# A change to a kernel

A Trainium2 kernel in raw Bass. Each change is traced through the code before it is run; then its result is given, and at the end why.

## The inputs

The reference program's inputs, by name, type and shape:

~~~text
L0_attn_x: float32 [8, 256, 128]
L0_attn_Wqkv: float32 [128, 384]
L0_attn_bqkv: float32 [384]
L0_attn_Wout: float32 [128, 128]
L0_attn_bout: float32 [128]
L0_attn_omega: float32 [2, 16, 8, 32]
L0_attn_quad_nodes: float32 [2]
L0_attn_quad_weights: float32 [2]
L0_ffn_wqkv: float32 [2, 128, 1536]
L0_ffn_q_scale: float32 [2, 64]
L0_ffn_k_scale: float32 [2, 64]
L0_ffn_wo: float32 [2, 512, 128]
L0_ffn_ln_g: float32 [2, 128]
L0_ffn_ln_b: float32 [2, 128]
L0_ffn_w1: float32 [2, 128, 682]
L0_ffn_b1: float32 [2, 682]
L0_ffn_w2: float32 [2, 341, 128]
L0_ffn_b2: float32 [2, 128]
~~~

## The kernel

This version passes the check below. Parts that the changes do not touch are left out, as marked.

~~~python
from contextlib import ExitStack
import concourse.bass as bass
import numpy as np
from concourse import mybir
P = 128
F32 = mybir.dt.float32
BF16 = mybir.dt.bfloat16
ALU = mybir.AluOpType
ACT = mybir.ActivationFunctionType
AXX = mybir.AxisListType.X
BATCH, SEQ, CH = 8, 256, 128
TILES = BATCH * SEQ // P
UPS = SEQ // P
DEPTH = 2
A_HEADS, A_DIM, A_M, A_R = 16, 8, 32, 2
A_FEAT = A_R * A_M
PAIRS = A_HEADS // 2
QUAD = 32
GH = P // QUAD
GROUPS = A_HEADS // GH
CLIP = 20.0
HEADS, DIM, WIN = 8, 64, 64
INNER = HEADS * DIM
HP = HEADS // 2
QK_SCALE = -8.0
KEYS = 2 * WIN
VCOL = DIM + 1
MASKED = 1e30
HID = CH * 4 * 2 // 3
HCH = -(-HID // P)
HLAST = HID - (HCH - 1) * P
EPS = 1e-5
# ... lines 33 to 38 left out
    power = (t - SEQ // 2) / np.float32(WIN // 2)
# ... lines 40 to 48 left out
    seen = (k <= q) & (q <= k + WIN)
    mask = np.where(seen, 0.0, MASKED)
    first = np.where(seen & (k >= WIN), 0.0, MASKED)
# ... lines 52 to 62 left out
def build(nc, x, Wqkv, bqkv, Wout, bout, omega, nodes, weights, wqkv, q_scale, k_scale, wo, ln_g, ln_b,
          w1, b1, w2, b2, c_rot_cos, c_rot_sin, c_masks, c_ident, c_causal, c_owner, c_node, out):
    with ExitStack() as ctx:
        def sb(name, shape, dt=F32):
            return ctx.enter_context(nc.sbuf_tensor(name, shape, dt))
        def sem(name):
            return ctx.enter_context(nc.semaphore(name))
        x1 = sb("x1", [P, TILES, CH])
        xc = sb("xc", [P, TILES, CH])
        ident = sb("ident", [P, P])
# ... lines 73 to 91 left out
        power = sb("power", [P, 4])
# ... lines 93 to 119 left out
        b_wo = sb("b_wo", [P, HP, CH])
# ... lines 121 to 123 left out
        hT = sb("hT", [P, WIN + SEQ + 1])
        b_x = sb("b_x", [P, CH])
# ... lines 126 to 133 left out
        b_v = sb("b_v", [P, UPS, HEADS, VCOL])
        b_vb = sb("b_vb", [P, UPS, HEADS, VCOL])
# ... lines 136 to 139 left out
        b_o = sb("b_o", [P, HEADS, DIM])
        b_oT = sb("b_oT", [P, HP, P])
# ... lines 142 to 159 left out
        wide = [ctx.enter_context(nc.psum_tensor(f"wide{i}", [P, 1024], F32)) for i in range(3)]
        bank = [ctx.enter_context(nc.psum_tensor(f"bank{i}", [P, 512], F32)) for i in range(2)]
# ... lines 162 to 211 left out
        xc_ready = sem("xc_ready")
# ... lines 213 to 215 left out
        b_rn_ready = sem("b_rn_ready")
# ... lines 217 to 221 left out
        hT_ps = sem("hT_ps")
        hT_sb = sem("hT_sb")
        qk_ps = sem("qk_ps")
        sq_sb = sem("sq_sb")
        v_ps = sem("v_ps")
        v_sb = sem("v_sb")
        vb_sb = sem("vb_sb")
# ... lines 229 to 237 left out
        o_ready = sem("o_ready")
        oT_ps = sem("oT_ps")
        oT_sb = sem("oT_sb")
        wo_ps = sem("wo_ps")
        attn_added = sem("attn_added")
# ... lines 243 to 261 left out
        FIRST_LOADS = 6
        X_LOADS = 2
        CONST_LOADS = 10 + 2 * DEPTH
        ATTN_LOADS = 2
        FFN_LOADS = 13
        TABLE_OPS = 3 * UPS * DEPTH
        ZEROED = 5
        B_SET = ZEROED + 2
        PARTS = 4
        STEPS_B = TILES
        STEPS_C = BATCH
        block = ctx.enter_context(nc.Block())
        def xt(buf, b, u=0, n=1):
            return buf[:, bass.ds(b * UPS + u, n), :]
        def flat(t):
            return t.rearrange("p a c -> p (a c)")
        def one(buf, b, u):
            return flat(xt(buf, b, u))
# ... lines 280 to 329 left out
        def _(pool):
            G = nc.gpsimd
# ... lines 332 to 334 left out
            def inverse_root(out, x):
                shape = list(out.shape)
                G.tensor_tensor(x, x, power[:, 2:3].broadcast_to(shape), ALU.add)
                pool.drain()
                return G.tensor_tensor(out, x, power[:, 0:1].broadcast_to(shape), ALU.pow)
            def copied(out, x, b):
                if isinstance(b, int):
                    return G.tensor_tensor(out, x, power[:, 3:4].unsqueeze(2).broadcast_to(list(out.shape)), ALU.add)
                return G.tensor_copy(out, x)
            def inverse_norm(out, x):
                G.tensor_tensor(out, x, power[:, 0:1].broadcast_to(list(out.shape)), ALU.pow)
                pool.drain()
                return G.tensor_scalar(out, out, 1e12, None, ALU.min)
            def a_rstds(i, g):
                pool.wait_ge(a_var[i], g + 1)
                inverse_root(rstd[:, i], st2[:, i, :, 1]).then_inc(a_rstd[i], 1)
            def a_head_norms(g):
                pool.wait_ge(a_ss_ready, g + 1)
                inverse_norm(a_rn[:], a_ss[:]).then_inc(a_rn_ready, 1)
            def a_step(g, front, back, back2):
                if back2:
                    a_rstds(1, g - 2)
                if front:
                    a_head_norms(g + 1)
                if back:
                    a_rstds(0, g - 1)
            def x_rstds(i, tiles):
                pool.wait_ge(x_var, i + 1)
                inverse_root(x_rstd[:, tiles], x_st2[:, tiles, 1]).then_inc(x_rstd_ready, 1)
# ... lines 364 to 367 left out
            for buf in (a_kz, a_vz):
                G.memset(buf[:], 0.0).then_inc(a_zeroed, 1)
            pool.wait_ge(a_zeroed, 2)
            G.memset(a_vz[:, :, :, A_DIM:A_DIM + 1], 1.0).then_inc(a_zeroed, 1)
            x_rstds(1, slice(UPS, TILES))
# ... lines 373 to 375 left out
            for buf in (b_v, b_vb):
                G.memset(buf[:], 1.0).then_inc(zeroed, 1)
            pool.wait_ge(const_loaded, CONST_LOADS * 16)
            for l in range(DEPTH):
                for u in range(UPS):
                    at = l * UPS + u
                    G.tensor_tensor(t_cos[:, at], rot_cos[:, u], qk_scale[:, l], ALU.mult).then_inc(tables_ready, 1)
                    for half in range(2):
                        here = slice(half * DIM // 2, (half + 1) * DIM // 2)
# ... lines 385 to 394 left out
            with pool.Fori(0, DEPTH) as l:
                pool.wait_ge(xc_ready, l * STEPS_C + 1)
                def taken(m, b, u):
                    pool.wait_ge(hT_ps, m)
                    copied(b_x[:].unsqueeze(1), xt(xc, b, u), b).then_inc(bx_ready, 1)
                def head_norms(m):
                    pool.wait_ge(b_ss_ready, m + 1)
                    inverse_norm(b_rn[:], b_ss[:]).then_inc(b_rn_ready, 1)
                m0 = l * STEPS_B
                copied(b_x[:].unsqueeze(1), xt(xc, 0, 0), 0).then_inc(bx_ready, 1)
                taken(m0 + 1, 0, 1)
                head_norms(m0)
                head_norms(m0 + 1)
                with pool.Fori(0, BATCH - 1) as b:
                    for u in range(UPS):
                        m = m0 + b * UPS + u
                        pool.wait_ge(xc_ready, l * STEPS_C + b + 2)
                        taken(m + 2, b + 1, u)
                        head_norms(m + 2)
                def stream_out(b):
                    copied(c_x[:], xt(xc, b, 0, UPS), b).then_inc(cx_ready, 1)
                    pool.drain()
                    G.tensor_tensor(xt(xc, b, 0, UPS), c_x[:], c_b2[:].unsqueeze(1).broadcast_to([P, UPS, CH]),
                                    ALU.add).then_inc(xb_ready, 1)
                def rstds(m):
                    pool.wait_ge(c_var, m + 1)
                    inverse_root(c_rstd[:], c_st2[:, :, 1]).then_inc(c_rstd_ready, 1)
                def c_read(m):
                    pool.wait_ge(fT_ps, m)
                    pool.wait_ge(xb_ready, m)
                m1 = l * STEPS_C
                pool.wait_ge(ffn_w_loaded, (l + 1) * (FFN_LOADS * 16))
                pool.wait_ge(attn_added, l * STEPS_B + 3 * UPS)
                stream_out(0)
                c_read(m1 + 1)
# ... lines 430 to 435 left out
                with pool.Fori(0, BATCH - 3) as b:
                    pool.wait_ge(attn_added, l * STEPS_B + b * UPS + 4 * UPS)
                    c_read(m1 + b + 3)
                    stream_out(b + 3)
                    rstds(m1 + b + 3)
            for f in range(PARTS + 1):
                if f < PARTS:
                    here = slice(f * TILES // PARTS, (f + 1) * TILES // PARTS)
                    pool.wait_ge(f_var, f + 1)
                    inverse_root(f_rstd[:, here], f_st2[:, here, 1]).then_inc(f_rstd_ready, 1)
                if f >= 1:
                    here = slice((f - 1) * TILES // PARTS, f * TILES // PARTS)
                    pool.wait_ge(f_normed, f)
                    G.tensor_tensor(f_y[:, here, :], f_y[:, here, :], x1[:, here, :], ALU.add).then_inc(f_ready, 1)
        @block.scalar
        def _(act):
            def copy(dst, src):
                return nc.scalar.activation(dst, src, ACT.Copy)
            def same(dst, src):
                return nc.scalar.activation(dst, src, ACT.Identity)
            act.wait_ge(quad_logs_in, 1)
            nc.scalar.activation(quad_t[:, 1], quad_t[:, 0], ACT.Ln).then_inc(quad_logs, 1)
            def a_squares(g):
                act.wait_ge(aqk_sb, (g + 1) * UPS)
                nc.scalar.activation(a_sq[:], a_qk[:], ACT.Square).then_inc(asq_sb, 1)
            def a_qkT_out(g):
                act.wait_ge(aqkT_ps, g + 1)
                copy(a_qkT[:], bank[0][:].rearrange("p (a t) -> p a t", a=2)).then_inc(aqkT_sb, 1)
            def a_pair_exp(g, p):
                act.wait_ge(feat_ps, g * PAIRS + p + 1)
                at = p % 2 * 512
                nc.scalar.activation(a_exp[:, p % 2], wide[0][:, at:at + 512].rearrange("p (a t) -> p a t", a=2),
                                     ACT.Exp, bias=feat_bias[:, 0:1]).then_inc(feat_exp, 1)
            def a_pair_off(g, p):
                act.wait_ge(aS_ps, g * PAIRS + p + 1)
                copy(a_S[:, p % 4, :, SEQ:SEQ + P],
                     wide[1][:, 512:512 + SEQ].rearrange("p (h t) -> p h t", t=P)).then_inc(aS_off, 1)
            def a_values(g):
                for u in range(UPS):
                    copy(a_vz[:, u, :, 0:A_DIM],
                         a_v[:, u].rearrange("p (h d) -> p h d", d=A_DIM)).then_inc(vz_ready, 1)
            def a_step(g, front, pairs, back):
                for k in range(PAIRS):
# ... lines 479 to 491 left out
                    if k == 2 and back:
                        act.wait_ge(av_done, g)
                        if pairs:
                            act.wait_ge(av_sb, (g + 1) * UPS)
                            a_values(g)
                        copy(a_oT[:], wide[2][:].rearrange("p (g t) -> p g t", t=SEQ)).then_inc(aoT_sb, 1)
                    if k == 6 and front:
                        a_qkT_out(g + 1)
            act.wait_ge(xnT_ps, 1)
            copy(xnT[:], bank[0][:, 0:SEQ].rearrange("p (u t) -> p u t", u=UPS)).then_inc(xnT_sb, 1)
            a_squares(0)
            for i, (lo, hi) in enumerate(((UPS, UPS + 8), (UPS + 8, TILES))):
# ... lines 504 to 519 left out
            a_step(BATCH - 1, False, True, True)
            a_step(BATCH, False, False, True)
            with act.Fori(0, DEPTH) as l:
                def b_shifted(m, u):
                    act.wait_ge(hT_ps, m + 1)
                    at = WIN + u * P
                    copy(hT[0:64, at:at + P], bank[0][0:64, 0:P]).then_inc(hT_sb, 1)
                    copy(hT[64:P, at + 1:at + 1 + P], bank[0][64:P, 0:P]).then_inc(hT_sb, 1)
                def b_squares(m):
                    for a in range(2):
                        here = slice(a * INNER, (a + 1) * INNER)
                        act.wait_ge(qk_ps, m * 2 + 1 + a)
                        nc.scalar.activation(b_sq[:, here], wide[1][:, here], ACT.Square).then_inc(sq_sb, 1)
                def b_values(m, u):
                    act.wait_ge(v_ps, m + 1)
                    each = wide[2][:, 0:INNER].rearrange("p (h d) -> p h d", h=HEADS)
                    copy(b_v[:, u, :, 0:DIM], each).then_inc(v_sb, 1)
                    copy(b_vb[0:WIN, u, :, 0:DIM], each[0:WIN]).then_inc(v_sb, 1)
                def b_values_before(u):
                    copy(b_vb[WIN:P, 1 - u, :, 0:DIM], b_v[WIN:P, u, :, 0:DIM]).then_inc(vb_sb, 1)
                def b_queries_keys(m, u):
                    act.wait_ge(qkT_ps, m + 1)
                    each = wide[0][:].rearrange("p (a k t) -> p a k t", a=2, t=P)
                    copy(b_qT[:], each[:, 0]).then_inc(qT_sb, 1)
                    copy(b_kz[0:DIM, :, 0, :, u, :],
                         each[0:DIM, 1].rearrange("p k (w t) -> p k w t", t=WIN)).then_inc(kz_sb, 1)
                def b_exp(m, half):
                    if half == 0:
                        act.wait_ge(mx_ready, m + 1)
                    for h in range(half * HEADS // 2, (half + 1) * HEADS // 2):
                        last = nc.scalar.activation(b_p[:, h], wide[0][:, h * KEYS:(h + 1) * KEYS], ACT.Exp,
                                                    bias=b_mx[:, h:h + 1], scale=-1.0)
                    last.then_inc(p_exp, 1)
                def b_step(m, u, ahead1, ahead2):
                    b_exp(m, 0)
                    b_exp(m, 1)
                    if ahead2:
                        b_shifted(m + 2, u)
                    if ahead1:
                        if not ahead2:
                            act.wait_ge(vb_sb, m)
                        b_values(m + 1, 1 - u)
                    act.wait_ge(pT_ps, m + 1)
                    copy(b_pT[:], wide[0][:].rearrange("p (h t) -> p h t", t=P)).then_inc(pT_sb, 1)
                    if ahead2:
                        b_squares(m + 2)
                    if ahead1:
                        b_queries_keys(m + 1, 1 - u)
                    b_values_before(u)
                    act.wait_ge(oT_ps, m + 1)
                    copy(b_oT[:], bank[0][:].rearrange("p (k t) -> p k t", t=P)).then_inc(oT_sb, 1)
                m0 = l * STEPS_B
                b_shifted(m0, 0)
                b_squares(m0)
                b_values(m0, 0)
                b_shifted(m0 + 1, 1)
                b_squares(m0 + 1)
                b_queries_keys(m0, 0)
                with act.Fori(0, BATCH - 1) as b:
                    for u in range(UPS):
                        b_step(m0 + b * UPS + u, u, True, True)
                b_step(m0 + TILES - 2, 0, True, False)
                b_step(m0 + TILES - 1, 1, False, False)
                def c_shifted(m):
                    act.wait_ge(fT_ps, m + 1)
                    same(hT[0:64, WIN:WIN + SEQ], wide[2][0:64, 512:512 + SEQ]).then_inc(fT_sb, 1)
                    same(hT[64:P, WIN + 1:WIN + 1 + SEQ], wide[2][64:P, 512:512 + SEQ]).then_inc(fT_sb, 1)
                def c_gelus(m, first):
                    act.wait_ge(w1_gate_ps, m + 1)
                    if not first:
                        act.wait_ge(act_ready, m * HCH)
                    for c in range(HCH):
                        last = nc.scalar.activation(c_gelu[:, c], wide[1][:, c * SEQ:(c + 1) * SEQ], ACT.Gelu,
                                                    bias=c_b1[:, 1, c:c + 1])
                    last.then_inc(gelu_sb, 1)
                def c_affine(m):
                    act.wait_ge(fhnT_ps, m + 1)
                    nc.scalar.activation(c_hT[:], bank[0][:, 0:SEQ], ACT.Identity, bias=c_lb[:],
                                         scale=c_lg[:]).then_inc(fhnT_sb, 1)
                def c_step(m, ahead, first=False):
                    if ahead >= 3:
                        c_shifted(m + 3)
                    if ahead >= 1:
                        c_gelus(m + 1, first)
                    if ahead >= 2:
                        c_affine(m + 2)
# ... lines 606 to 616 left out
        def _(dve):
            V = nc.vector
            def mult(out, a, b):
                return V.tensor_tensor(out, a, b, ALU.mult)
            def stats(tiles, st6, st2, own=True):
                if own:
                    dve.drain()
                for i, t in enumerate(tiles):
                    V.bn_stats(st6[:, i], t)
                dve.drain()
                for i in range(len(tiles)):
                    last = V.bn_aggr(st2[:, i], st6[:, i])
                return last
            def normalised(out, t, i, st2, rstd):
                return V.tensor_scalar(out, t, st2[:, i, 0:1], rstd[:, i:i + 1], ALU.subtract, ALU.mult)
            def then(ins):
                ins.then_inc(prep_dve, 1)
                prep_count[0] += 1
                dve.wait_ge(prep_dve, prep_count[0])
# ... lines 636 to 642 left out
            def x_normalised(i):
                return normalised(xn[:, i], x1[:, i], i, x_st2, x_rstd)
            def a_biased_qk(g):
                dve.wait_ge(aqkv_ps, g + 1)
                for u in range(UPS):
                    V.tensor_tensor(a_qk[:, u], bank[u][:, 0:2 * CH], a_bqkv[:, 0:2 * CH], ALU.add).then_inc(aqk_sb, 1)
            def a_biased_v(g, first=False):
                if not first:
                    dve.wait_ge(vz_ready, g * UPS)
                for u in range(UPS):
                    V.tensor_tensor(a_v[:, u], bank[u][:, 2 * CH:3 * CH], a_bqkv[:, 2 * CH:3 * CH],
                                    ALU.add).then_inc(av_sb, 1)
            def a_squared_norms(g):
                dve.wait_ge(asq_sb, g + 1)
                V.tensor_reduce(out=a_ss[:], in_=a_sq[:].rearrange("p u (h d) -> p (u h) d", d=A_DIM),
                                axis=AXX, op=ALU.add).then_inc(a_ss_ready, 1)
            def a_normalised(g):
                dve.wait_ge(a_rn_ready, g + 1)
                dve.wait_ge(aqk_sb, (g + 1) * UPS)
                for u in range(UPS):
                    r = a_rn[:, u * 2 * A_HEADS:(u + 1) * 2 * A_HEADS].unsqueeze(2)
                    mult(a_qkn[:, u].rearrange("p (h d) -> p h d", d=A_DIM),
                         a_qk[:, u].rearrange("p (h d) -> p h d", d=A_DIM),
                         r.broadcast_to([P, 2 * A_HEADS, A_DIM])).then_inc(aqkn_ready, 1)
            def a_pair_clip(g, p):
                dve.wait_ge(feat_exp, g * PAIRS + p + 1)
                V.tensor_scalar(a_qf[:, p % 2], a_exp[:, p % 2, 0], feat_ends[:, 0:1], feat_ends[:, 1:2],
                                ALU.max, ALU.min).then_inc(feat_clip, 1)
                for hh in range(2):
                    rows = slice(64 * hh, 64 * hh + 64)
                    V.tensor_scalar(a_kz[rows, p % 2, hh], a_exp[rows, p % 2, 1], feat_ends[rows, 0:1],
                                    feat_ends[rows, 1:2], ALU.max, ALU.min).then_inc(feat_clip, 1)
            def a_pair_diag(g, p):
                dve.wait_ge(aS_ps, g * PAIRS + p + 1)
                mult(a_S[:, p % 4, :, 0:SEQ].rearrange("p h (a t) -> p h a t", t=P),
                     wide[1][:, 0:512].rearrange("p (h a t) -> p h a t", h=2, t=P),
                     causal[:].unsqueeze(1).unsqueeze(1).broadcast_to([P, 2, 2, P])).then_inc(aS_diag, 1)
# ... lines 680 to 692 left out
            def a_projected(g):
                dve.wait_ge(ay_ps, g + 1)
                V.tensor_tensor(a_y[:], bank[1][:, 0:SEQ].rearrange("p (u c) -> p u c", u=UPS),
                                a_bout[:].unsqueeze(1).broadcast_to([P, UPS, CH]), ALU.add)
                stats([a_y[:, u] for u in range(UPS)], st6[:, 0], st2[:, 0]).then_inc(a_var[0], 1)
            def a_residual(g):
                dve.wait_ge(a_rstd[0], g + 1)
                for u in range(UPS):
                    normalised(a_y[:, u], a_y[:, u], u, st2[:, 0], rstd[:, 0])
                dve.drain()
                V.tensor_tensor(xt(x1, g, 0, UPS), xt(x1, g, 0, UPS), a_y[:], ALU.add)
                stats([one(x1, g, u) for u in range(UPS)], st6[:, 1], st2[:, 1]).then_inc(a_var[1], 1)
            def a_input2(g):
                dve.wait_ge(a_rstd[1], g + 1)
                for u in range(UPS):
                    ins = normalised(one(xc, g, u), one(x1, g, u), u, st2[:, 1], rstd[:, 1])
                ins.then_inc(xc_ready, 1)
# ... lines 710 to 776 left out
            with dve.Fori(0, DEPTH) as l:
                each = "p (a h d) -> p a h d"
                halves = "p (a h b d) -> p a h b d"
                def table(t, u):
                    return t[:, bass.ds(l * UPS + u, 1)].rearrange("p o a d -> p (o a) d")
                def b_cosine(m, u, first=False):
                    if not first:
                        dve.wait_ge(rot_ready, m)
                    for a in range(2):
                        dve.wait_ge(sq_sb, m * 2 + 1 + a)
                        here = slice(a * INNER, (a + 1) * INNER)
                        mult(b_ra[:, here].rearrange("p (h d) -> p h d", d=DIM),
                             wide[1][:, here].rearrange("p (h d) -> p h d", d=DIM),
                             table(t_cos, u)[:, a].unsqueeze(1).broadcast_to([P, HEADS, DIM])).then_inc(rot_a, 1)
                def b_sine(m, u):
                    src = wide[1][:].rearrange(halves, a=2, h=HEADS, b=2)
                    dst = b_rb[:].rearrange(halves, a=2, h=HEADS, b=2)
                    for half in range(2):
                        sin = table(t_sin, u)[:, :, half * DIM // 2:(half + 1) * DIM // 2]
                        mult(dst[:, :, :, half, :], src[:, :, :, 1 - half, :],
                             sin.unsqueeze(2).broadcast_to([P, 2, HEADS, DIM // 2])).then_inc(rot_a, 1)
                def b_squared_norms(m):
                    V.tensor_reduce(out=b_ss[:], in_=b_sq[:].rearrange("p (h d) -> p h d", d=DIM),
                                    axis=AXX, op=ALU.add).then_inc(b_ss_ready, 1)
                def b_rotated(m):
                    dve.wait_ge(rot_a, m * 4 + 4)
                    V.tensor_tensor(b_ra[:], b_ra[:], b_rb[:], ALU.add).then_inc(rot_sum, 1)
                def b_normalised(m):
                    dve.wait_ge(rot_sum, m + 1)
                    dve.wait_ge(b_rn_ready, m + 1)
                    mult(b_qk_rot[:].rearrange("p (h d) -> p h d", d=DIM), b_ra[:].rearrange("p (h d) -> p h d", d=DIM),
                         b_rn[:].unsqueeze(2).broadcast_to([P, 2 * HEADS, DIM])).then_inc(rot_ready, 1)
                def b_odd_keys(m, u):
                    dve.wait_ge(qkT_ps, m + 1)
                    V.tensor_copy(b_kz[DIM:P, :, 1, :, u, :], wide[0][DIM:P, 512:1024].rearrange(
                        "p (k w t) -> p k w t", w=2, t=WIN)).then_inc(kz_sb, 1)
                def b_maximum(m):
                    dve.wait_ge(s_ps, m + 1)
                    V.tensor_reduce(out=b_mx[:], in_=wide[0][:].rearrange("p (h j) -> p h j", j=KEYS),
                                    axis=AXX, op=ALU.min).then_inc(mx_ready, 1)
                def b_weighted(m):
                    dve.wait_ge(o_ps, m + 1)
                    o_v = wide[2][:].rearrange("p (g c) -> p g c", c=512)[:, :, 0:4 * VCOL]
                    o_v = o_v.rearrange("p g (h d) -> p g h d", d=VCOL)
                    rs = b_rs[:].rearrange("p (g h) -> p g h", g=2).unsqueeze(3)
                    V.reciprocal(rs, o_v[:, :, :, DIM:VCOL]).then_inc(rs_ready, 1)
                    dve.wait_ge(rs_ready, m + 1)
                    mult(b_o[:].rearrange("p (g h) d -> p g h d", g=2), o_v[:, :, :, 0:DIM],
                         rs.broadcast_to([P, 2, HEADS // 2, DIM])).then_inc(o_ready, 1)
                def b_step(m, b, u, ahead1, ahead2):
                    if ahead2:
                        b_cosine(m + 2, u)
                    if ahead1:
                        b_odd_keys(m + 1, 1 - u)
                    if ahead2:
                        b_squared_norms(m + 2)
                    b_weighted(m)
                    if ahead2:
                        b_sine(m + 2, u)
                    if ahead1:
                        b_maximum(m + 1)
                    if ahead2:
                        b_rotated(m + 2)
                    dve.wait_ge(wo_ps, m + 1)
                    V.tensor_tensor(one(xc, b, u), one(xc, b, u), bank[1][:, 0:CH],
                                    ALU.add).then_inc(attn_added, 1)
                    if ahead2:
                        b_normalised(m + 2)
                m0 = l * STEPS_B
                for n in range(2):
                    b_cosine(m0 + n, n, first=n == 0)
                    b_squared_norms(m0 + n)
                    if n:
                        b_maximum(m0)
                    b_sine(m0 + n, n)
                    b_rotated(m0 + n)
                    b_normalised(m0 + n)
                    if n == 0:
                        b_odd_keys(m0, 0)
                with dve.Fori(0, BATCH - 1) as b:
                    for u in range(UPS):
                        b_step(m0 + b * UPS + u, b, u, True, True)
                b_step(m0 + TILES - 2, BATCH - 1, 0, True, False)
                b_step(m0 + TILES - 1, BATCH - 1, 1, False, False)
                tiles = [bank[1][:, u * CH:(u + 1) * CH] for u in range(UPS)]
                def c_stats(m):
                    dve.wait_ge(fh_ps, m + 1)
                    stats(tiles, c_st6, c_st2, own=False).then_inc(c_var, 1)
                def c_normalised(m):
                    dve.wait_ge(c_rstd_ready, m + 1)
                    for u in range(UPS):
                        normalised(c_hn[:, u], tiles[u], u, c_st2, c_rstd).then_inc(fhn_ready, 1)
                def c_gated(m):
                    dve.wait_ge(w1_ps, m + 1)
                    dve.wait_ge(gelu_sb, m + 1)
                    for c in range(HCH):
                        V.scalar_tensor_tensor(out=c_act[:, c], in0=wide[0][:, c * SEQ:(c + 1) * SEQ],
                                               scalar=c_b1[:, 0, c:c + 1], in1=c_gelu[:, c],
                                               op0=ALU.add, op1=ALU.mult).then_inc(act_ready, 1)
                def c_added(m, b):
                    dve.wait_ge(xb_ready, m + 1)
                    V.tensor_tensor(xt(xc, b, 0, UPS), xt(xc, b, 0, UPS),
                                    wide[2][:, 0:SEQ].rearrange("p (u c) -> p u c", u=UPS),
                                    ALU.add).then_inc(xc_ready, 1)
                def c_step(m, b, ahead, first=False):
                    if ahead >= 2:
                        c_normalised(m + 2)
                    if ahead >= 3:
                        c_stats(m + 3)
                    if not first:
                        dve.wait_ge(w2_ps, m + 1)
                    if ahead >= 1:
                        c_gated(m + 1)
                    if not first:
                        c_added(m, b)
# ... lines 892 to 913 left out
        def _(pe):
            T = nc.tensor
            def x_turned(tiles, where, at):
                for i in tiles:
                    pe.wait_ge(xn_ready, i + 1)
                    last = T.transpose(where[:, (i - at) * P:(i - at + 1) * P], xn[:, i], ident[:])
                return last
            def a_qkv(g):
                pe.wait_ge(xnT_sb, g + 1)
                for u in range(UPS):
                    last = T.matmul(bank[u][:, 0:3 * CH], xnT[:, u], a_wqkv[:], start=True, stop=True)
                last.then_inc(aqkv_ps, 1)
            def a_qk_turned(g):
                pe.wait_ge(aqkn_ready, (g + 1) * UPS)
                for a in range(2):
                    for u in range(UPS):
                        last = T.transpose(bank[0][:, a * SEQ + u * P:a * SEQ + (u + 1) * P],
                                           a_qkn[:, u, a * CH:(a + 1) * CH], ident[:])
                last.then_inc(aqkT_ps, 1)
            def a_pair_feat(g, p):
                half = p % 2 * 512
                T.matmul(wide[0][:, half:half + 512], omega_pad[:, 2 * p:2 * p + 2, :].rearrange("p a f -> p (a f)"),
                         a_qkT[:].rearrange("p a t -> p (a t)"), start=True, stop=True).then_inc(feat_ps, 1)
            def a_pair_scores(g, p):
                pe.wait_ge(feat_clip, g * (3 * PAIRS) + 3 * p + 3)
                if not (p == 0 and isinstance(g, int) and g == 0):
                    pe.wait_ge(aS_diag, g * PAIRS + p)
                    pe.wait_ge(aS_off, g * PAIRS + p)
                for hh in range(2):
                    for keys, queries, at in ((1, 1, hh * SEQ), (0, 0, hh * SEQ + P), (0, 1, 512 + hh * P)):
                        last = T.matmul(wide[1][:, at:at + P], a_kz[:, p % 2, hh, keys * P:(keys + 1) * P],
                                        a_qf[:, p % 2, queries * P:(queries + 1) * P], start=True, stop=True)
                last.then_inc(aS_ps, 1)
            def a_values(g, grp):
                pe.wait_ge(aS_diag, g * PAIRS + 2 * grp + 2)
                pe.wait_ge(aS_off, g * PAIRS + 2 * grp + 2)
                for keys in range(UPS):
                    for j in range(GH):
                        p, hh = 2 * grp + j // 2, j % 2
                        weights = a_S[:, p % 4, hh, P:P + SEQ] if keys == 0 else a_S[:, p % 4, hh, 0:P]
                        last = T.matmul(wide[2][j * QUAD:(j + 1) * QUAD, grp * SEQ + keys * P:(grp + 1) * SEQ],
                                        a_vz[:, keys, grp * GH + j], weights,
                                        start=keys == 0, stop=keys == UPS - 1)
                if grp == GROUPS - 1:
                    last.then_inc(av_done, 1)
            def a_turned_back(g):
                pe.wait_ge(aoT_sb, g + 1)
                for u in range(UPS):
                    for grp in range(GROUPS):
                        last = T.transpose(bank[u][:, grp * P:(grp + 1) * P], a_oT[:, grp, u * P:(u + 1) * P],
                                           ident[:])
                last.then_inc(ao_ps, 1)
# ... lines 966 to 1001 left out
            pe.wait_ge(first_loaded, FIRST_LOADS * 16)
            x_turned(range(UPS), bank[0], 0).then_inc(xnT_ps, 1)
            a_qkv(0)
            x_turned(range(UPS, UPS + 8), wide[0], UPS).then_inc(xnT_all_ps, 1)
            x_turned(range(UPS + 8, TILES), wide[1], UPS + 8).then_inc(xnT_all_ps, 1)
            pe.wait_ge(av_sb, UPS)
            a_qk_turned(0)
# ... lines 1009 to 1015 left out
            a_step(BATCH - 1, False, True, True)
            a_step(BATCH, False, False, True)
            pe.wait_ge(masks_ready, 2)
            with pe.Fori(0, DEPTH) as l:
                def b_stream(m):
                    pe.wait_ge(bx_ready, m + 1)
                    T.transpose(bank[0][:, 0:P], b_x[:], ident[:]).then_inc(hT_ps, 1)
                def b_qk(m, u, first=False):
                    pe.wait_ge(hT_sb, m * 2 + 2)
                    if not first:
                        pe.wait_ge(rot_a, m * 4)
                    at = WIN + u * P
                    for a in range(2):
                        T.matmul(wide[1][:, a * INNER:(a + 1) * INNER], hT[:, at:at + P],
                                 b_wqkv[:, a * INNER:(a + 1) * INNER], start=True, stop=True).then_inc(qk_ps, 1)
                def b_values(u):
                    at = WIN + u * P
                    T.matmul(wide[2][:, 0:INNER], hT[:, at:at + P], b_wqkv[:, 2 * INNER:3 * INNER],
                             start=True, stop=True).then_inc(v_ps, 1)
                def b_turn(m):
                    pe.wait_ge(rot_ready, m + 1)
                    for c in range(2 * HP):
                        last = T.transpose(wide[0][:, c * P:(c + 1) * P], b_qk_rot[:, c * P:(c + 1) * P], ident[:])
                    last.then_inc(qkT_ps, 1)
                def b_scores(u):
                    kind = 0 if u == 0 else 1
                    for half in range(2):
                        T.matmul(wide[0][:, half * 512:half * 512 + 512], ident_bf[:],
                                 masks[:, kind].rearrange("p h j -> p (h j)"), start=True, stop=False)
                        for k in range(half * HP // 2, (half + 1) * HP // 2):
                            out_k = wide[0][:, k * 2 * KEYS:(k + 1) * 2 * KEYS]
                            out_k = out_k.rearrange("p (h c t) -> p h c t", h=2, t=WIN)
                            for c in range(2):
                                for w in range(2):
                                    keys = b_kz[:, k, :, c, 1 - u if c > w else u, :]
                                    last = T.matmul(out_k[w * WIN:(w + 1) * WIN, :, c, :],
                                                    b_qT[:, k, w * WIN:(w + 1) * WIN], keys,
                                                    start=False, stop=k % 2 == 1 and c == 1)
                    last.then_inc(s_ps, 1)
                def b_queries_keys_out(m):
                    pe.wait_ge(qT_sb, m + 1)
                    pe.wait_ge(kz_sb, m * 2 + 2)
                def b_step(m, u, ahead1, ahead2):
                    if ahead2:
                        b_stream(m + 2)
                    for half in range(2):
                        pe.wait_ge(p_exp, m * 2 + 1 + half)
                        for h in range(half * HEADS // 2, (half + 1) * HEADS // 2):
                            last = T.transpose(wide[0][:, h * P:(h + 1) * P], b_p[:, h], ident[:])
                    last.then_inc(pT_ps, 1)
                    if ahead2:
                        b_qk(m + 2, u)
                    pe.wait_ge(pT_sb, m + 1)
                    if ahead1:
                        b_turn(m + 1)
                    pe.wait_ge(v_sb, m * 2 + 4 if ahead1 else m * 2 + 2)
                    for h in range(HEADS):
                        for w in range(2):
                            at = h // 4 * 512 + h % 4 * VCOL
                            last = T.matmul(wide[2][w * WIN:(w + 1) * WIN, at:at + VCOL],
                                            b_pT[:, h, w * WIN:(w + 1) * WIN], (b_vb, b_v)[w][:, u, h, :],
                                            start=True, stop=True)
                    last.then_inc(o_ps, 1)
                    if ahead1:
                        b_queries_keys_out(m + 1)
                        b_scores(1 - u)
                    pe.wait_ge(o_ready, m + 1)
                    for k in range(HP):
                        last = T.transpose(bank[0][:, k * P:(k + 1) * P],
                                           b_o[:, 2 * k:2 * k + 2].rearrange("p h d -> p (h d)"), ident[:])
                    last.then_inc(oT_ps, 1)
                    if ahead2:
                        b_values(u)
                    pe.wait_ge(oT_sb, m + 1)
                    for k in range(HP):
                        last = T.matmul(bank[1][:, 0:CH], b_oT[:, k], b_wo[:, k], start=k == 0, stop=k == HP - 1)
                    last.then_inc(wo_ps, 1)
                m0 = l * STEPS_B
                pe.wait_ge(attn_w_loaded, (l + 1) * (ATTN_LOADS * 16))
                b_stream(m0)
                b_qk(m0, 0, first=True)
                pe.wait_ge(xc_ready, (l + 1) * STEPS_C)
                b_values(0)
                b_stream(m0 + 1)
                b_qk(m0 + 1, 1)
                b_turn(m0)
                b_queries_keys_out(m0)
                b_scores(0)
                pe.wait_ge(v_sb, m0 * 2 + 2)
                b_values(1)
                with pe.Fori(0, BATCH - 1) as b:
                    for u in range(UPS):
                        b_step(m0 + b * UPS + u, u, True, True)
                b_step(m0 + TILES - 2, 0, True, False)
                b_step(m0 + TILES - 1, 1, False, False)
                def c_stream(m):
                    pe.wait_ge(cx_ready, m + 1)
                    for u in range(UPS):
                        last = T.transpose(wide[2][:, 512 + u * P:512 + (u + 1) * P], c_x[:, u], ident[:])
                    last.then_inc(fT_ps, 1)
                def c_back(m):
                    pe.wait_ge(fT_sb, m * 2 + 2)
                    for u in range(UPS):
                        at = WIN + u * P
                        last = T.transpose(bank[1][:, u * P:(u + 1) * P], hT[:, at:at + P], ident[:])
                    last.then_inc(fh_ps, 1)
                def c_normed(m):
                    pe.wait_ge(fhn_ready, (m + 1) * UPS)
                    for u in range(UPS):
                        last = T.transpose(bank[0][:, u * P:(u + 1) * P], c_hn[:, u], ident[:])
                    last.then_inc(fhnT_ps, 1)
                def c_hidden(m, g):
                    for c in range(HCH):
                        last = T.matmul(wide[g][:, c * SEQ:(c + 1) * SEQ], c_w1[:, g, c * P:(c + 1) * P],
                                        c_hT[:], start=True, stop=True)
                    last.then_inc(w1_gate_ps if g else w1_ps, 1)
                def c_step(m, ahead, first=False):
                    if ahead >= 1:
                        pe.wait_ge(fhnT_sb, m + 2)
# ... lines 1135 to 1170 left out
_INS = ['L0_attn_x', 'L0_attn_Wqkv', 'L0_attn_bqkv', 'L0_attn_Wout', 'L0_attn_bout', 'L0_attn_omega',
        'L0_attn_quad_nodes', 'L0_attn_quad_weights', 'L0_ffn_wqkv', 'L0_ffn_q_scale', 'L0_ffn_k_scale',
        'L0_ffn_wo', 'L0_ffn_ln_g', 'L0_ffn_ln_b', 'L0_ffn_w1', 'L0_ffn_b1', 'L0_ffn_w2', 'L0_ffn_b2']
def kernel(**inputs):
# ... lines 1175 to 1179 left out
    for name, a in [(n, inputs[n]) for n in _INS] + list(constants.items()):
        a = np.ascontiguousarray(a)
        arrays[name] = a
        args.append(nc.dram_tensor(name, a.shape, mybir.dt.from_np(a.dtype), kind="ExternalInput").ap())
    result = nc.dram_tensor("result", (BATCH, SEQ, CH), F32, kind="ExternalOutput").ap()
# ... lines 1185 to 1188 left out
~~~

## The check

Each version is built for the chip and then run in the instruction-level simulator with its race detector on. The run must end, and the outputs must be finite and agree with the reference within bounds. A version can fail by a data race, a semaphore race, a deadlock, NaN or inf, wrong values, a read of memory that it has not written, or a refusal by the build. The simulator fills memory that was never written with NaN and refuses most reads of bytes that still belong to an earlier tile. The race detector takes semaphore waits and drains, with what follows from them, as order. Queue order serves between TensorE's matmuls and transposes, except in the row-tile case below; on another engine it does not order a compute instruction's write after an earlier compute instruction's read, whatever the distance. It also counts as data races, when nothing orders them, two engines on one PSUM bank and 32-partition quadrant, reads included; two matmuls from different row tiles of one tiling mode into one bank and quadrant; and two Pool instructions in which different Q7 cores both read or both write the same 16 partitions, the cores being counted from each operand's start partition. A wait on an engine's compute instruction covers its earlier compute instructions. Most reads of SBUF or PSUM bytes last written under another tensor's name are refused, padding included.

## Change 1, to the kernel above

~~~diff
--- before.py
+++ after.py
@@ -400,17 +400,39 @@
                 def head_norms(m):
                     pool.wait_ge(b_ss_ready, m + 1)
                     inverse_norm(b_rn[:], b_ss[:]).then_inc(b_rn_ready, 1)
+                def values_beside(m, u):
+                    pool.drain()
+                    pool.wait_ge(v_sb, m + 1)
+                    for n, (here, at) in enumerate (((slice(0, WIN), u), (slice(WIN, P), 1 - u))):
+                        if n:
+                            pool.drain()
+                        zero = power[here, 3:4].unsqueeze(2).broadcast_to([WIN, HEADS, DIM])
+                        last = G.tensor_tensor(b_vb[here, u, :, 0:DIM], b_v[here, at, :, 0:DIM], zero, ALU.add)
+                    last.then_inc(vb_sb, 1)
+                    pool.drain()
                 m0 = l * STEPS_B
                 copied(b_x[:].unsqueeze(1), xt(xc, 0, 0), 0).then_inc(bx_ready, 1)
                 taken(m0 + 1, 0, 1)
                 head_norms(m0)
+                values_beside(m0, 0)
+                pool.wait_ge(xc_ready, l * STEPS_C + 2)
+                taken(m0 + 2, 1, 0)
                 head_norms(m0 + 1)
-                with pool.Fori(0, BATCH - 1) as b:
+                with pool.Fori(0, BATCH - 2) as b:
                     for u in range(UPS):
                         m = m0 + b * UPS + u
-                        pool.wait_ge(xc_ready, l * STEPS_C + b + 2)
-                        taken(m + 2, b + 1, u)
+                        values_beside(m + 1, 1 - u)
+                        if u == 1:
+                            pool.wait_ge(xc_ready, l * STEPS_C + b + 3)
+                        taken(m + 3, b + 1 + u, 1 - u)
                         head_norms(m + 2)
+                m2 = m0 + TILES - 4
+                values_beside(m2 + 1, 1)
+                taken(m2 + 3, BATCH - 1, 1)
+                head_norms(m2 + 2)
+                values_beside(m2 + 2, 0)
+                head_norms(m2 + 3)
+                values_beside(m2 + 3, 1)
                 def stream_out(b):
                     copied(c_x[:], xt(xc, b, 0, UPS), b).then_inc(cx_ready, 1)
                     pool.drain()
@@ -523,8 +545,8 @@
                 def b_shifted(m, u):
                     act.wait_ge(hT_ps, m + 1)
                     at = WIN + u * P
-                    copy(hT[0:64, at:at + P], bank[0][0:64, 0:P]).then_inc(hT_sb, 1)
-                    copy(hT[64:P, at + 1:at + 1 + P], bank[0][64:P, 0:P]).then_inc(hT_sb, 1)
+                    copy(hT[0:64, at:at + P], bank[1][0:64, 0:P]).then_inc(hT_sb, 1)
+                    copy(hT[64:P, at + 1:at + 1 + P], bank[1][64:P, 0:P]).then_inc(hT_sb, 1)
                 def b_squares(m):
                     for a in range(2):
                         here = slice(a * INNER, (a + 1) * INNER)
@@ -534,9 +556,6 @@
                     act.wait_ge(v_ps, m + 1)
                     each = wide[2][:, 0:INNER].rearrange("p (h d) -> p h d", h=HEADS)
                     copy(b_v[:, u, :, 0:DIM], each).then_inc(v_sb, 1)
-                    copy(b_vb[0:WIN, u, :, 0:DIM], each[0:WIN]).then_inc(v_sb, 1)
-                def b_values_before(u):
-                    copy(b_vb[WIN:P, 1 - u, :, 0:DIM], b_v[WIN:P, u, :, 0:DIM]).then_inc(vb_sb, 1)
                 def b_queries_keys(m, u):
                     act.wait_ge(qkT_ps, m + 1)
                     each = wide[0][:].rearrange("p (a k t) -> p a k t", a=2, t=P)
@@ -550,14 +569,19 @@
                         last = nc.scalar.activation(b_p[:, h], wide[0][:, h * KEYS:(h + 1) * KEYS], ACT.Exp,
                                                     bias=b_mx[:, h:h + 1], scale=-1.0)
                     last.then_inc(p_exp, 1)
-                def b_step(m, u, ahead1, ahead2):
+                def b_out_turned(m):
+                    act.wait_ge(oT_ps, m + 1)
+                    copy(b_oT[:], bank[0][:].rearrange("p (k t) -> p k t", t=P)).then_inc(oT_sb, 1)
+                def b_step(m, u, back, ahead1, ahead2):
+                    if back:
+                        b_out_turned(m - 1)
+                    if ahead2:
+                        act.wait_ge(v_ps, m + 2)
+                        b_shifted(m + 2, u)
                     b_exp(m, 0)
                     b_exp(m, 1)
-                    if ahead2:
-                        b_shifted(m + 2, u)
                     if ahead1:
-                        if not ahead2:
-                            act.wait_ge(vb_sb, m)
+                        act.wait_ge(vb_sb, m + 1)
                         b_values(m + 1, 1 - u)
                     act.wait_ge(pT_ps, m + 1)
                     copy(b_pT[:], wide[0][:].rearrange("p (h t) -> p h t", t=P)).then_inc(pT_sb, 1)
@@ -565,9 +589,6 @@
                         b_squares(m + 2)
                     if ahead1:
                         b_queries_keys(m + 1, 1 - u)
-                    b_values_before(u)
-                    act.wait_ge(oT_ps, m + 1)
-                    copy(b_oT[:], bank[0][:].rearrange("p (k t) -> p k t", t=P)).then_inc(oT_sb, 1)
                 m0 = l * STEPS_B
                 b_shifted(m0, 0)
                 b_squares(m0)
@@ -575,11 +596,14 @@
                 b_shifted(m0 + 1, 1)
                 b_squares(m0 + 1)
                 b_queries_keys(m0, 0)
-                with act.Fori(0, BATCH - 1) as b:
+                b_step(m0, 0, False, True, True)
+                b_step(m0 + 1, 1, True, True, True)
+                with act.Fori(1, BATCH - 1) as b:
                     for u in range(UPS):
-                        b_step(m0 + b * UPS + u, u, True, True)
-                b_step(m0 + TILES - 2, 0, True, False)
-                b_step(m0 + TILES - 1, 1, False, False)
+                        b_step(m0 + b * UPS + u, u, True, True, True)
+                b_step(m0 + TILES - 2, 0, True, True, False)
+                b_step(m0 + TILES - 1, 1, True, False, False)
+                b_out_turned(m0 + TILES - 1)
                 def c_shifted(m):
                     act.wait_ge(fT_ps, m + 1)
                     same(hT[0:64, WIN:WIN + SEQ], wide[2][0:64, 512:512 + SEQ]).then_inc(fT_sb, 1)
@@ -823,7 +847,17 @@
                     dve.wait_ge(rs_ready, m + 1)
                     mult(b_o[:].rearrange("p (g h) d -> p g h d", g=2), o_v[:, :, :, 0:DIM],
                          rs.broadcast_to([P, 2, HEADS // 2, DIM])).then_inc(o_ready, 1)
-                def b_step(m, b, u, ahead1, ahead2):
+                def b_added(m, b, u):
+                    dve.wait_ge(wo_ps, m + 1)
+                    V.tensor_tensor(one(xc, b, u), one(xc, b, u), bank[1][:, 0:CH],
+                                    ALU.add).then_inc(attn_added, 1)
+                def b_step(m, b, u, back, ahead1, ahead2):
+                    b_maximum(m)
+                    if ahead1:
+                        b_rotated(m + 1)
+                        b_normalised(m + 1)
+                    if back:
+                        b_added(m - 1, b, u - 1)
                     if ahead2:
                         b_cosine(m + 2, u)
                     if ahead1:
@@ -833,31 +867,24 @@
                     b_weighted(m)
                     if ahead2:
                         b_sine(m + 2, u)
-                    if ahead1:
-                        b_maximum(m + 1)
-                    if ahead2:
-                        b_rotated(m + 2)
-                    dve.wait_ge(wo_ps, m + 1)
-                    V.tensor_tensor(one(xc, b, u), one(xc, b, u), bank[1][:, 0:CH],
-                                    ALU.add).then_inc(attn_added, 1)
-                    if ahead2:
-                        b_normalised(m + 2)
                 m0 = l * STEPS_B
-                for n in range(2):
-                    b_cosine(m0 + n, n, first=n == 0)
-                    b_squared_norms(m0 + n)
-                    if n:
-                        b_maximum(m0)
-                    b_sine(m0 + n, n)
-                    b_rotated(m0 + n)
-                    b_normalised(m0 + n)
-                    if n == 0:
-                        b_odd_keys(m0, 0)
-                with dve.Fori(0, BATCH - 1) as b:
+                b_cosine(m0, 0, first=True)
+                b_squared_norms(m0)
+                b_sine(m0, 0)
+                b_rotated(m0)
+                b_normalised(m0)
+                b_cosine(m0 + 1, 1)
+                b_odd_keys(m0, 0)
+                b_squared_norms(m0 + 1)
+                b_sine(m0 + 1, 1)
+                b_step(m0, 0, 0, False, True, True)
+                b_step(m0 + 1, 0, 1, True, True, True)
+                with dve.Fori(1, BATCH - 1) as b:
                     for u in range(UPS):
-                        b_step(m0 + b * UPS + u, b, u, True, True)
-                b_step(m0 + TILES - 2, BATCH - 1, 0, True, False)
-                b_step(m0 + TILES - 1, BATCH - 1, 1, False, False)
+                        b_step(m0 + b * UPS + u, b, u, True, True, True)
+                b_step(m0 + TILES - 2, BATCH - 1, 0, True, True, False)
+                b_step(m0 + TILES - 1, BATCH - 1, 1, True, False, False)
+                b_added(m0 + TILES - 1, BATCH - 1, 1)
                 tiles = [bank[1][:, u * CH:(u + 1) * CH] for u in range(UPS)]
                 def c_stats(m):
                     dve.wait_ge(fh_ps, m + 1)
@@ -1019,7 +1046,7 @@
             with pe.Fori(0, DEPTH) as l:
                 def b_stream(m):
                     pe.wait_ge(bx_ready, m + 1)
-                    T.transpose(bank[0][:, 0:P], b_x[:], ident[:]).then_inc(hT_ps, 1)
+                    T.transpose(bank[1][:, 0:P], b_x[:], ident[:]).then_inc(hT_ps, 1)
                 def b_qk(m, u, first=False):
                     pe.wait_ge(hT_sb, m * 2 + 2)
                     if not first:
@@ -1055,20 +1082,39 @@
                 def b_queries_keys_out(m):
                     pe.wait_ge(qT_sb, m + 1)
                     pe.wait_ge(kz_sb, m * 2 + 2)
-                def b_step(m, u, ahead1, ahead2):
+                def b_out_turn(m):
+                    pe.wait_ge(o_ready, m + 1)
+                    for k in range(HP):
+                        last = T.transpose(bank[0][:, k * P:(k + 1) * P],
+                                           b_o[:, 2 * k:2 * k + 2].rearrange("p h d -> p (h d)"), ident[:])
+                    last.then_inc(oT_ps, 1)
+                def b_out(m):
+                    pe.wait_ge(oT_sb, m + 1)
+                    for k in range(HP):
+                        last = T.matmul(bank[1][:, 0:CH], b_oT[:, k], b_wo[:, k], start=k == 0, stop=k == HP - 1)
+                    last.then_inc(wo_ps, 1)
+                def b_step(m, u, back, ahead1, ahead2):
+                    if back:
+                        b_out_turn(m - 1)
+                    if ahead1:
+                        b_values(1 - u)
                     if ahead2:
+                        if back:
+                            pe.wait_ge(attn_added, m - 1)
                         b_stream(m + 2)
+                        b_qk(m + 2, u)
                     for half in range(2):
                         pe.wait_ge(p_exp, m * 2 + 1 + half)
                         for h in range(half * HEADS // 2, (half + 1) * HEADS // 2):
                             last = T.transpose(wide[0][:, h * P:(h + 1) * P], b_p[:, h], ident[:])
                     last.then_inc(pT_ps, 1)
-                    if ahead2:
-                        b_qk(m + 2, u)
+                    if back:
+                        b_out(m - 1)
                     pe.wait_ge(pT_sb, m + 1)
                     if ahead1:
                         b_turn(m + 1)
-                    pe.wait_ge(v_sb, m * 2 + 4 if ahead1 else m * 2 + 2)
+                        pe.wait_ge(v_sb, m + 2)
+                    pe.wait_ge(vb_sb, m + 1)
                     for h in range(HEADS):
                         for w in range(2):
                             at = h // 4 * 512 + h % 4 * VCOL
@@ -1079,17 +1125,6 @@
                     if ahead1:
                         b_queries_keys_out(m + 1)
                         b_scores(1 - u)
-                    pe.wait_ge(o_ready, m + 1)
-                    for k in range(HP):
-                        last = T.transpose(bank[0][:, k * P:(k + 1) * P],
-                                           b_o[:, 2 * k:2 * k + 2].rearrange("p h d -> p (h d)"), ident[:])
-                    last.then_inc(oT_ps, 1)
-                    if ahead2:
-                        b_values(u)
-                    pe.wait_ge(oT_sb, m + 1)
-                    for k in range(HP):
-                        last = T.matmul(bank[1][:, 0:CH], b_oT[:, k], b_wo[:, k], start=k == 0, stop=k == HP - 1)
-                    last.then_inc(wo_ps, 1)
                 m0 = l * STEPS_B
                 pe.wait_ge(attn_w_loaded, (l + 1) * (ATTN_LOADS * 16))
                 b_stream(m0)
@@ -1101,13 +1136,16 @@
                 b_turn(m0)
                 b_queries_keys_out(m0)
                 b_scores(0)
-                pe.wait_ge(v_sb, m0 * 2 + 2)
-                b_values(1)
-                with pe.Fori(0, BATCH - 1) as b:
+                pe.wait_ge(v_sb, m0 + 1)
+                b_step(m0, 0, False, True, True)
+                b_step(m0 + 1, 1, True, True, True)
+                with pe.Fori(1, BATCH - 1) as b:
                     for u in range(UPS):
-                        b_step(m0 + b * UPS + u, u, True, True)
-                b_step(m0 + TILES - 2, 0, True, False)
-                b_step(m0 + TILES - 1, 1, False, False)
+                        b_step(m0 + b * UPS + u, u, True, True, True)
+                b_step(m0 + TILES - 2, 0, True, True, False)
+                b_step(m0 + TILES - 1, 1, True, False, False)
+                b_out_turn(m0 + TILES - 1)
+                b_out(m0 + TILES - 1)
                 def c_stream(m):
                     pe.wait_ge(cx_ready, m + 1)
                     for u in range(UPS):
~~~

### Trace

1. Hunks in order.
 - Pool: adds `values_beside` (b_v to b_vb, waits v_sb, increments vb_sb, drains), moves `taken` one tile further ahead, and re-splits the loop.
 - ACT: `b_shifted` reads bank[1] instead of bank[0]. b_values drops its b_vb copy, and `b_values_before` goes. The oT copy moves to the next step, and b_shifted moves ahead of the exps behind a v_ps wait. The prologue is peeled.
 - DVE: `b_added(m-1)` is delayed one step. Maximum, rotated and normalised move to the step's head. The prologue is reordered.
 - PE: `b_stream` writes bank[1][:, 0:P]. `b_out_turn` and `b_out` are delayed one step. b_values(m+1) moves to the step's head, the v_sb wait is renumbered, and vb_sb and attn_added waits are added.

2. Pool indices. In the loop m = m0+2b+u. For u=0, tile m+3 is batch b+1, half 1; for u=1 it is batch b+2, half 0. `taken(m + 3, b + 1 + u, 1 - u)` matches both, and `xc_ready ... b + 3` covers batch b+2. At b=5, m reaches m0+11. The tail does values 13, 14, 15, taken 15 and norms 14, 15. Each number occurs once, so the counts close.

3. Pool legality and cores. Operands are SBUF fp32, shape [64, 8, 64], with `power` column 3 as the added term. The second add starts at partition 64, so its cores are counted anew there and differ from those of full-width ops reading `power`. Drains stand before the first add, between the two, and after the second. No Pool pair is left unordered.

4. Can b_v or b_vb be overwritten early? ACT b_values(m+1) writes b_v[:, 1-u], which values_beside(m) reads; `act.wait_ge(vb_sb, m + 1)` orders that. The PE reader o(m-1) precedes b_values(m+1) on PE, and ACT waits v_ps m+2. Pool writes b_vb[:, u] after v_sb m+1, which follows v_ps m+1, issued behind o(m-2). For m0 the upper half comes from the memset ones or the former layer, so it is written memory. These accesses are ordered.

5. Deadlock, step m=5. PE: b_out_turn(4) needs o_ready 5 from DVE step 4. v_ps then becomes 7. b_stream(7) needs bx_ready 8, which Pool's taken(7) gave in its iteration 4, and attn_added 4, which b_added(3) gave in DVE step 4. ACT gets oT_ps 5, v_ps 7 and hT_ps 8, and gives hT_sb 16. PE b_qk(7) needs that and rot_a 28, from sine(6) in DVE step 4. DVE maximum(5) needs s_ps 6 from PE step 4; mx_ready lets the exps go. PE b_out(4) raises wo_ps to 5 for b_added(4). ACT b_values(6) needs vb_sb 6 from Pool values_beside(5). No cycle. First step: PE v_sb m0+1 is met by ACT's prologue b_values. Last step: it waits vb_sb 16 and the tail finishes tile 15.

6. hT. For u=0, the shifted copy also writes column WIN+P, rows 64 to 127, which block 1 reads for tile m+1. b_qk(m+1) ran earlier on PE, and b_values(m+1) raises v_ps to m+2, which ACT awaits before b_shifted(m+2). The added wait gives that order.

7. wide[2] and bank[0] in steady state. b_values(m+1) overwrites o(m-1) after o_ready m. o(m) overwrites the values after `pe.wait_ge(v_sb, m + 2)`. bank[0] now holds only oT in this phase, and b_out waits for the ACT copy before the next oT. wide[0] and wide[1] keep p_exp, pT_sb, kz_sb, qT_sb and rot_a in front of their rewrites. Those close.

8. bank[1] in steady state. It is shared by b_stream(m+2), read by ACT, and b_out(m-1), read by DVE. b_stream(m+2) waits attn_added m-1, so b_added(m-2) has read. b_qk(m+2) waits hT_sb, so ACT has read before b_out(m-1) writes. At m=14, without ahead2, b_out(13) follows o_ready 14; weighted(13) comes after b_added(12) on DVE, and a wait covers earlier instructions. Closed.

9. DVE and the residual. `one(xc, b, u - 1)` with u=0 gives tile 2b-1, tile m-1, as wanted. b_rn is rewritten for m+2 after b_ss_ready m+3, behind b_normalised(m+1). cosine(m+2) waits rot_ready m+2, guarding b_ra and b_rb.

10. Entry to the loop: who last used bank[1] before `b_stream(m0)`? In layer 1 it was c_back's output, whose last reader c_normalised raises fhn_ready; PE waits for that in c_normed. Layer 0 differs. The last reader is `a_projected(7)`, on DVE: `V.tensor_tensor(a_y[:], bank[1][:, 0:SEQ]...`, behind ay_ps 8, raised by PE's final a_step.

11. What does PE await between raising ay_ps 8 and writing bank[1]? The printed lines are `pe.wait_ge(masks_ready, 2)`, attn_w_loaded 32 and, in b_stream, `bx_ready, m + 1` = 1. Pool raises bx_ready after only xc_ready 1, that is, a_input2(0), batch 0. DVE's a_input2(0) says nothing about a_projected(7), which comes many steps later. The wait that would cover batch 7, `pe.wait_ge(xc_ready, (l + 1) * STEPS_C)` = 8, still stands after b_stream and b_qk, in front of b_values(0). Before the change b_stream wrote bank[0], and bank[1] was first rewritten by the output projection, past that wait.

12. Consequence. PE can transpose tile 0 into bank[1][:, 0:128], all four quadrants, while DVE reads columns 0 to 255 of the same bank. The Trainium skill's page "PSUM — Partial Sum Buffer" states that a TensorE write and a VectorE read on one bank and quadrant at once raise a collision and give wrong data. PE's later xc_ready 8 wait is too late to order the first transpose. The tail of a_step and the producers of masks_ready are left out; the wait would help only if its increments came after DVE's read for batch 7, and its name points to mask preparation.

13. Weighing. Steady-state reuse is guarded, and the deadlock trips close. The entry to layer 0 leaves the moved b_stream(m0) write with no printed order after a_projected(7). The detector would report that pair before values are compared. Forecast: a data race on PSUM bank[1], with residual doubt for the unseen lines.

Verdict before the run: it fails with a data race (chance of passing: 24 in 100).

### Result

The version passed the check.

## Why change 1 passed

A near version failed with a data race:

~~~text
RaceCondition: Serialization hazard (Pool instruction with Q7 core 4 reading SBUF partitions 64-79 then Pool instruction with Q7 core 0 reading SBUF partitions 64-79): the earlier instruction is Pool instruction #88 and engine Pool is only synchronized with Pool instructions through #87 when the current instruction issues; two Q7 cores both reading, or both writing, the same 16 SBUF partitions at the same time can corrupt data and hang the Pool engine (seen on trn2 hardware). Make the Pool engine wait for the earlier instruction's completion before it issues the current one.
Earlier instruction:
[cut]
~~~

From that version to this one:

~~~diff
--- before.py
+++ after.py
@@ -402,9 +402,13 @@
                     inverse_norm(b_rn[:], b_ss[:]).then_inc(b_rn_ready, 1)
                 def values_beside(m, u):
+                    pool.drain()
                     pool.wait_ge(v_sb, m + 1)
-                    for here, at in ((slice(0, WIN), u), (slice(WIN, P), 1 - u)):
+                    for n, (here, at) in enumerate (((slice(0, WIN), u), (slice(WIN, P), 1 - u))):
+                        if n:
+                            pool.drain()
                         zero = power[here, 3:4].unsqueeze(2).broadcast_to([WIN, HEADS, DIM])
                         last = G.tensor_tensor(b_vb[here, u, :, 0:DIM], b_v[here, at, :, 0:DIM], zero, ALU.add)
                     last.then_inc(vb_sb, 1)
+                    pool.drain()
                 m0 = l * STEPS_B
                 copied(b_x[:].unsqueeze(1), xt(xc, 0, 0), 0).then_inc(bx_ready, 1)
~~~

It passes because the two places most open to a race are both ordered.

The near version's fault was in the new `values_beside`. Its second add starts at partition 64, so Q7 core 0 reads partitions 64-79. A full-width Pool instruction reads those partitions through core 4. The message names exactly these cores, with Pool synchronised only through #87. Instruction #88 is likely the closing `tensor_scalar` of `head_norms(m0)`, whose inner `pool.drain()` covers the `pow` before it. In the near version `values_beside` waited only on `v_sb`, an ACT semaphore, which does not cover #88.

The passing version drains on entry, between the halves and at the end. The first two stand between an earlier full-width instruction and the second add; the last stands before a later one. The near version had none of these three drains; no version with only one or two of them is shown. The deciding rule, two cores on the same 16 partitions, comes from the message.

The moved `b_stream(m0)` is ordered through Pool. `bx_ready` is raised inside the `DEPTH` loop, after Pool's first-phase work. That work includes `a_rstds(0, g - 1)`, whose wait reaches `a_var[0]` 8 for the last batch. DVE raises it in `a_projected`, behind the read of `bank[1]`. The calls themselves are not printed, so this link is likely.

On a chip. No chip run of this version is shown, and a pass in the simulator leaves that open.

The trace in hindsight. Step 11 went wrong: "Pool raises bx_ready after only xc_ready 1". It took the nearest wait for the only one and skipped what Pool's stream must do earlier. The printed `a_rstds` has `pool.wait_ge(a_var[i], g + 1)`, and Pool's `a_step` calls it with `g - 1` and `g - 2`. `a_projected` raises `a_var[0]` after reading `bank[1]`, and PE's `pe.wait_ge(bx_ready, m + 1)` carries that order to the transpose. Following Pool backwards from its first `bx_ready` would have shown it.

Step 12 therefore cites the PSUM collision rule correctly but for accesses that do not overlap, and step 13's forecast falls with it.

Step 3 did meet the near version's danger, noting that the cores are counted anew from partition 64 and that drains stand around the adds. It was right, though it named no earlier instruction. The counts in steps 2, 5 and 8 hold on recount.

To carry over. When a PSUM write moves to another bank at a phase's entry, follow the whole earlier stream of the engine whose semaphore it awaits, not only the last wait before the increment. When a Pool operand newly starts at partition 64, check that a drain or a wait on Pool's own completion separates it from full-width Pool instructions on both sides.
